# Attention score passes: regrouped row-max tiles, causal/window mask moved from score matmuls to the exponentials, single max buffers and a new set order

A Trainium2 kernel in Tile, reviewed for correctness before it was run.

## The reference

~~~python
import numpy as np
import jax
import jax.numpy as jnp
def _softmax(x, axis=-1):
    return jax.nn.softmax(x, axis=axis)
def _gelu(x):
    return jax.nn.gelu(x, approximate=True)
def _silu(x):
    return jax.nn.silu(x)
def _sigmoid(x):
    return jax.nn.sigmoid(x)
def _layernorm(x, axis=-1, eps=1e-05):
    m = jnp.mean(x, axis=axis, keepdims=True)
    v = jnp.var(x, axis=axis, keepdims=True)
    return (x - m) / jnp.sqrt(v + eps)
def _scatter_add(tgt, idx, src, axis=0):
    return tgt.at[idx].add(src)
def _segment_sum(src, seg, n):
    return jax.ops.segment_sum(src, seg, n)
kernel_name = 'mk_seq_postln_d1_jaxref_r8_f50421'
def setup_inputs(seed: int=0):
    np.random.seed(seed)
    _w = jnp.asarray
    def _L0_attn_setup():
        import jax, jax.numpy as jnp
        import numpy as np
        EMB_DIM = 128
        N_HEADS = 16
        HEAD_DIM = EMB_DIM // N_HEADS
        WINDOW = 128
        B, T = (4, 256)
        key = jax.random.key(seed)
        k1, k2, k3 = jax.random.split(key, 3)
        x = jax.random.normal(k1, (B, T, EMB_DIM), dtype=jnp.float32)
        s1 = 1.0 / np.sqrt(EMB_DIM)
        w_qkv = jax.random.uniform(k2, (3 * EMB_DIM, EMB_DIM), jnp.float32, -s1, s1)
        w_out = jax.random.uniform(k3, (EMB_DIM, EMB_DIM), jnp.float32, -s1, s1)
        return {'x': x, 'w_qkv': w_qkv, 'w_out': w_out}
    _L0_attn_in = _L0_attn_setup()
    def _L0_ffn_setup():
        import jax, jax.numpy as jnp
        import numpy as np
        H = 16
        TOP_K = 2
        EPS = 1e-05
        def _layer_norm(x, g, b):
            m = x.mean(-1, keepdims=True)
            v = ((x - m) ** 2).mean(-1, keepdims=True)
            return (x - m) * jax.lax.rsqrt(v + EPS) * g + b
        def _block(x, ln1_g, ln1_b, ln2_g, ln2_b, w_qkv, w_o, w_gate, w1, b1, w2, b2):
            B, S, D = x.shape
            hd = D // H
            h = _layer_norm(x, ln1_g, ln1_b)
            qkv = h @ w_qkv
            q, k, v = jnp.split(qkv, 3, axis=-1)
            q = q.reshape(B, S, H, hd)
            k = k.reshape(B, S, H, hd)
            v = v.reshape(B, S, H, hd)
            scores = jnp.einsum('bqhd,bkhd->bhqk', q, k) * hd ** (-0.5)
            causal = jnp.tril(jnp.ones((S, S), bool))
            scores = jnp.where(causal, scores, jnp.finfo(scores.dtype).min)
            attn = jax.nn.softmax(scores, axis=-1)
            o = jnp.einsum('bhqk,bkhd->bqhd', attn, v).reshape(B, S, D)
            x_resid = x + o @ w_o
            moe_in = _layer_norm(x_resid, ln2_g, ln2_b)
            N = B * S
            xf = moe_in.reshape(N, D)
            probs = jax.nn.softmax(xf @ w_gate, axis=-1)
            top_w, top_i = jax.lax.top_k(probs, TOP_K)
            top_w = top_w / top_w.sum(-1, keepdims=True)
            E = w1.shape[0]
            out = jnp.zeros_like(xf)
            for e in range(E):
                gate_e = jnp.sum(jnp.where(top_i == e, top_w, 0.0), axis=-1)
                he = jax.nn.gelu(xf @ w1[e] + b1[e])
                out = out + gate_e[:, None] * (he @ w2[e] + b2[e])
            return out.reshape(B, S, D) + x_resid
        key = jax.random.key(seed)
        ks = jax.random.split(key, 12)
        B, S, D, F, E = (8, 64, 128, 512, 8)
        inp = {'x': jax.random.normal(ks[0], (B, S, D), jnp.float32), 'ln1_g': jnp.ones((D,), jnp.float32), 'ln1_b': jnp.zeros((D,), jnp.float32), 'ln2_g': jnp.ones((D,), jnp.float32), 'ln2_b': jnp.zeros((D,), jnp.float32), 'w_qkv': jax.random.normal(ks[1], (D, 3 * D), jnp.float32) * D ** (-0.5), 'w_o': jax.random.normal(ks[2], (D, D), jnp.float32) * D ** (-0.5), 'w_gate': jax.random.normal(ks[3], (D, E), jnp.float32) * D ** (-0.5), 'w1': jax.random.normal(ks[4], (E, D, F), jnp.float32) * D ** (-0.5), 'b1': jnp.zeros((E, F), jnp.float32), 'w2': jax.random.normal(ks[5], (E, F, D), jnp.float32) * F ** (-0.5), 'b2': jnp.zeros((E, D), jnp.float32)}
        return inp
    _L0_ffn_in = _L0_ffn_setup()
    _d = {'L0_attn_x': _L0_attn_in['x'], 'L0_attn_w_qkv': _L0_attn_in['w_qkv'], 'L0_attn_w_out': _L0_attn_in['w_out'], 'L0_ffn_ln1_g': _L0_ffn_in['ln1_g'], 'L0_ffn_ln1_b': _L0_ffn_in['ln1_b'], 'L0_ffn_ln2_g': _L0_ffn_in['ln2_g'], 'L0_ffn_ln2_b': _L0_ffn_in['ln2_b'], 'L0_ffn_w_qkv': _L0_ffn_in['w_qkv'], 'L0_ffn_w_o': _L0_ffn_in['w_o'], 'L0_ffn_w_gate': _L0_ffn_in['w_gate'], 'L0_ffn_w1': _L0_ffn_in['w1'], 'L0_ffn_b1': _L0_ffn_in['b1'], 'L0_ffn_w2': _L0_ffn_in['w2'], 'L0_ffn_b2': _L0_ffn_in['b2']}
    _x0 = _d['L0_attn_x']
    _d['L0_attn_x'] = jax.random.normal(jax.random.fold_in(jax.random.key(seed), 1), (8, 512, 128), dtype=_x0.dtype)
    del _x0
    return _d
def reference(L0_attn_x, L0_attn_w_qkv, L0_attn_w_out, L0_ffn_ln1_g, L0_ffn_ln1_b, L0_ffn_ln2_g, L0_ffn_ln2_b, L0_ffn_w_qkv, L0_ffn_w_o, L0_ffn_w_gate, L0_ffn_w1, L0_ffn_b1, L0_ffn_w2, L0_ffn_b2):
    def _L0_attn_ref(x, w_qkv, w_out):
        import jax, jax.numpy as jnp
        import numpy as np
        EMB_DIM = 128
        N_HEADS = 16
        HEAD_DIM = EMB_DIM // N_HEADS
        WINDOW = 128
        B, T = (4, 256)
        Bs, Ts, C = x.shape
        scale = HEAD_DIM ** (-0.5)
        qkv = x @ w_qkv.T
        qkv = qkv.reshape(Bs, Ts, 3, N_HEADS, HEAD_DIM)
        qkv = jnp.transpose(qkv, (2, 0, 3, 1, 4))
        q, k, v = (qkv[0], qkv[1], qkv[2])
        scores = jnp.einsum('bhtd,bhsd->bhts', q, k) * scale
        i = jnp.arange(Ts)[:, None]
        j = jnp.arange(Ts)[None, :]
        allowed = (j <= i) & (j >= i - WINDOW)
        scores = jnp.where(allowed[None, None], scores, -jnp.inf)
        attn = jax.nn.softmax(scores, axis=-1)
        out = jnp.einsum('bhts,bhsd->bhtd', attn, v)
        out = jnp.transpose(out, (0, 2, 1, 3)).reshape(Bs, Ts, C)
        return out @ w_out.T
    def _L0_ffn_ref(x, ln1_g, ln1_b, ln2_g, ln2_b, w_qkv, w_o, w_gate, w1, b1, w2, b2):
        import jax, jax.numpy as jnp
        import numpy as np
        H = 16
        TOP_K = 2
        EPS = 1e-05
        def _layer_norm(x, g, b):
            m = x.mean(-1, keepdims=True)
            v = ((x - m) ** 2).mean(-1, keepdims=True)
            return (x - m) * jax.lax.rsqrt(v + EPS) * g + b
        def _block(x, ln1_g, ln1_b, ln2_g, ln2_b, w_qkv, w_o, w_gate, w1, b1, w2, b2):
            B, S, D = x.shape
            hd = D // H
            h = _layer_norm(x, ln1_g, ln1_b)
            qkv = h @ w_qkv
            q, k, v = jnp.split(qkv, 3, axis=-1)
            q = q.reshape(B, S, H, hd)
            k = k.reshape(B, S, H, hd)
            v = v.reshape(B, S, H, hd)
            scores = jnp.einsum('bqhd,bkhd->bhqk', q, k) * hd ** (-0.5)
            causal = jnp.tril(jnp.ones((S, S), bool))
            scores = jnp.where(causal, scores, jnp.finfo(scores.dtype).min)
            attn = jax.nn.softmax(scores, axis=-1)
            o = jnp.einsum('bhqk,bkhd->bqhd', attn, v).reshape(B, S, D)
            x_resid = x + o @ w_o
            moe_in = _layer_norm(x_resid, ln2_g, ln2_b)
            N = B * S
            xf = moe_in.reshape(N, D)
            probs = jax.nn.softmax(xf @ w_gate, axis=-1)
            top_w, top_i = jax.lax.top_k(probs, TOP_K)
            top_w = top_w / top_w.sum(-1, keepdims=True)
            E = w1.shape[0]
            out = jnp.zeros_like(xf)
            for e in range(E):
                gate_e = jnp.sum(jnp.where(top_i == e, top_w, 0.0), axis=-1)
                he = jax.nn.gelu(xf @ w1[e] + b1[e])
                out = out + gate_e[:, None] * (he @ w2[e] + b2[e])
            return out.reshape(B, S, D) + x_resid
        return _block(x, ln1_g, ln1_b, ln2_g, ln2_b, w_qkv, w_o, w_gate, w1, b1, w2, b2)
    x = L0_attn_x
    x = _layernorm(x + _L0_attn_ref(x, L0_attn_w_qkv, L0_attn_w_out), axis=-1)
    x = _layernorm(x + _L0_ffn_ref(x, L0_ffn_ln1_g, L0_ffn_ln1_b, L0_ffn_ln2_g, L0_ffn_ln2_b, L0_ffn_w_qkv, L0_ffn_w_o, L0_ffn_w_gate, L0_ffn_w1, L0_ffn_b1, L0_ffn_w2, L0_ffn_b2), axis=-1)
    return x
_drawn_inputs = setup_inputs
def setup_inputs(seed=0):
    import zlib
    import numpy as np
    out = dict(_drawn_inputs(seed))
    spreads = {'L0_ffn_ln1_g': (1.0, 0.2),
     'L0_ffn_ln1_b': (0.0, 0.1),
     'L0_ffn_ln2_g': (1.0, 0.2),
     'L0_ffn_ln2_b': (0.0, 0.1),
     'L0_ffn_b1': (0.0, 0.331),
     'L0_ffn_b2': (0.0, 0.1)}
    factors = {}
    for name, (base, spread) in spreads.items():
        noise = np.random.default_rng([zlib.crc32(name.encode()), seed]).standard_normal(out[name].shape)
        drawn = base * np.exp(spread * noise) if base else spread * noise
        out[name] = jnp.asarray(drawn.astype(out[name].dtype))
    for name, factor in factors.items():
        out[name] = (out[name] * factor).astype(out[name].dtype)
    return out
~~~

## The kernel before

This version passed the check below.

~~~python
from collections import deque
from contextlib import ExitStack
import concourse.bass as bass
import concourse.tile as tile
from concourse import mybir
from concourse.masks import make_identity
from concourse._compat import with_exitstack
F32 = mybir.dt.float32
BF16 = mybir.dt.bfloat16
AF = mybir.ActivationFunctionType
ALU = mybir.AluOpType
AX = mybir.AxisListType
PSUM = bass.MemoryType.PSUM
P = 128
B, S, D = 8, 512, 128
NT = S // P
H, HD = 16, 8
R = 4
HP = 32
E, F = 8, 512
NF = F // P
EPS = 1e-5
NEG = -1e30
SCALE = HD ** -0.5
LAG = 16
@with_exitstack
def attn_moe_kernel(
    ctx: ExitStack,
    tc: tile.TileContext,
    x: bass.AP,
    a_w_qkv: bass.AP,
    a_w_out: bass.AP,
    ln1_g: bass.AP,
    ln1_b: bass.AP,
    ln2_g: bass.AP,
    ln2_b: bass.AP,
    f_w_qkv: bass.AP,
    f_w_o: bass.AP,
    w_gate: bass.AP,
    w1: bass.AP,
    b1: bass.AP,
    w2: bass.AP,
    b2: bass.AP,
    out: bass.AP,
):
    nc = tc.nc
    cp = ctx.enter_context(tc.tile_pool(name="const", bufs=1))
    keep = ctx.enter_context(tc.tile_pool(name="keep", bufs=1))
    ps = ctx.enter_context(tc.tile_pool(name="ps", bufs=2, space=PSUM))
    dram = ctx.enter_context(tc.tile_pool(name="dram", bufs=1, space=bass.MemoryType.DRAM))
    def big(name):
        return ps.tile([P, 2, 512], F32, tag="big", name=name, bufs=2)
    def small(name):
        return ps.tile([P, 512], F32, tag="small", name=name, bufs=4)
    ident = cp.tile([P, P], F32, name="ident")
    make_identity(nc, ident)
    masks = cp.tile([P, 2, 4, P], BF16, name="masks")
    eye = cp.tile([P, 2, HP], BF16, name="eye")
    with tc.tile_pool(name="mload", bufs=1) as ml:
        mask_f = ml.tile([P, 2, 4, P], F32, name="mask_f")
        eye_f = ml.tile([P, 2, HP], F32, name="eye_f")
        nc.gpsimd.memset(mask_f, 0.0)
        nc.gpsimd.memset(eye_f, 0.0)
        for r in range(R):
            g = slice(HP * r, HP * (r + 1))
            nc.gpsimd.affine_select(
                out=mask_f[g, 0], in_=mask_f[g, 0], compare_op=ALU.is_ge, fill=NEG,
                base=0, pattern=[[-HP, 4], [1, P]], channel_multiplier=-1,
            )
            nc.gpsimd.affine_select(
                out=mask_f[g, 1], in_=mask_f[g, 1], compare_op=ALU.is_ge, fill=NEG,
                base=0, pattern=[[HP, 4], [-1, P]], channel_multiplier=1,
            )
            nc.gpsimd.affine_select(
                out=eye_f[g], in_=eye_f[g], compare_op=ALU.not_equal, fill=1.0,
                base=0, pattern=[[0, 2], [-1, HP]], channel_multiplier=1,
            )
        nc.vector.tensor_copy(
            masks.rearrange("p a c m -> p (a c m)"), mask_f.rearrange("p a c m -> p (a c m)")
        )
        nc.vector.tensor_copy(eye.rearrange("p a i -> p (a i)"), eye_f.rearrange("p a i -> p (a i)"))
    GT, LT = 0, 1
    kmask = cp.tile([P, 4], F32, name="kmask")
    nc.vector.tensor_reduce(
        out=kmask, in_=ident.rearrange("p (r v d) -> p v r d", r=R, v=4), axis=AX.XY, op=ALU.add
    )
    augp = cp.tile([P, 4], F32, name="augp")
    nc.vector.tensor_reduce(
        out=augp, in_=ident.rearrange("p (r w d) -> p d w r", r=R, w=4)[:, 0], axis=AX.X, op=ALU.add
    )
    aug = cp.tile([P, 4], F32, name="aug")
    nc.vector.tensor_scalar(aug, augp, -1.0, None, ALU.mult)
    def aug_of(v):
        return (v + 2) % 4
    nhalf = cp.tile([P, NT], F32, name="nhalf")
    nc.gpsimd.memset(nhalf, -0.5)
    rev = cp.tile([P, NT, E], F32, name="rev")
    for e in range(E):
        nc.gpsimd.memset(rev[:, :, e], float(E - e))
    NV = E * NF + 4
    rows = cp.tile([NV, P], F32, name="rows")
    nc.scalar.dma_start(rows[0 : E * NF, :], b1.rearrange("e (c p) -> (e c) p", p=P))
    for i, v in enumerate((ln1_g, ln1_b, ln2_g, ln2_b)):
        nc.scalar.dma_start(rows[E * NF + i : E * NF + i + 1, :], v.rearrange("(o p) -> o p", o=1))
    pr = small("prow")
    nc.tensor.transpose(pr[:, 0:NV], rows, ident[0:NV, 0:NV])
    cols = cp.tile([P, NV], F32, name="cols")
    nc.vector.tensor_copy(cols, pr[:, 0:NV])
    b1_sb = cols[:, 0 : E * NF].rearrange("p (e c) -> p e c", c=NF)
    lnp = cols[:, E * NF : NV]
    wg_sb = cp.tile([P, E], F32, name="wg_sb")
    nc.scalar.dma_start(wg_sb, w_gate)
    b2_sb = cp.tile([E, D], F32, name="b2_sb")
    nc.scalar.dma_start(b2_sb, b2)
    w_in = [cp.tile([P, 3, D], F32, name=f"w_in{L}") for L in range(2)]
    wo = [cp.tile([P, D], F32, name=f"wo{L}") for L in range(2)]
    with tc.tile_pool(name="wload", bufs=1) as wl:
        w0 = wl.tile([P, 4, D], F32, name="w0")
        nc.sync.dma_start(w0[:, 0:3, :], a_w_qkv.rearrange("(c p) d -> p c d", p=P))
        nc.sync.dma_start(w0[:, 3, :], a_w_out)
        nc.scalar.dma_start(w_in[1], f_w_qkv.rearrange("d (c o) -> d c o", c=3))
        nc.scalar.dma_start(wo[1], f_w_o)
        pw = small("pw")
        for c in range(4):
            nc.tensor.transpose(pw[:, c * P : (c + 1) * P], w0[:, c, :], ident)
        nc.vector.tensor_copy(w_in[0].rearrange("p c o -> p (c o)"), pw[:, 0 : 3 * P])
        nc.scalar.copy(wo[0], pw[:, 3 * P : 4 * P])
    xsum = keep.tile([P, B, NT, D], F32, name="xsum")
    xfT = keep.tile([P, B, S], F32, name="xfT")
    w1_sb = keep.tile([P, E, F], F32, name="w1_sb")
    gates_d = dram.tile([B, E, S], F32, name="gates_d")
    def layer_norm(pool, src, dst, name, eng):
        st = pool.tile([P, NT, 6], F32, tag="st", name=f"st_{name}", bufs=2)
        mv = pool.tile([P, NT, 2], F32, tag="mv", name=f"mv_{name}", bufs=2)
        rstd = pool.tile([P, NT], F32, tag="rstd", name=f"rstd_{name}", bufs=2)
        for t in range(NT):
            nc.vector.bn_stats(st[:, t, :], src[:, t, :])
        for t in range(NT):
            nc.vector.bn_aggr(mv[:, t, :], st[:, t, :])
        nc.gpsimd.tensor_scalar(rstd, mv[:, :, 1], EPS, None, ALU.add)
        nc.gpsimd.tensor_tensor(rstd, rstd, nhalf, ALU.pow)
        for t in range(NT):
            eng.tensor_scalar(
                dst[:, t, :], src[:, t, :], mv[:, t, 0:1], rstd[:, t : t + 1],
                ALU.subtract, ALU.mult,
            )
    with tc.tile_pool(name="att", bufs=2) as ap, tc.manual_schedule(
        engines={mybir.EngineType.PE}
    ):
        vbuf = []
        for i in range(2):
            t = ap.tile([P, NT, R, 4, HP], F32, name=f"vbuf{i}", bufs=1)
            nc.gpsimd.memset(t, 0.0)
            for v in range(4):
                c = 16 + v % 2
                nc.gpsimd.memset(t[:, :, :, v, c : c + 1], 1.0)
            vbuf.append(t)
        mxbuf = {}
        for vp in range(2):
            for i in range(2):
                t = ap.tile([P, NT, P], F32, name=f"mxbuf{vp}_{i}", bufs=1)
                nc.gpsimd.memset(t, 0.0)
                mxbuf[vp, i] = t
        xin, x1, actT, osb, qc, kv = {}, {}, {}, {}, {}, {}
        def load_x(b):
            xin[b] = ap.tile([P, NT, D], F32, tag="xin", name=f"xin{b}", bufs=3)
            nc.sync.dma_start(xin[b], x[b].rearrange("(t p) d -> p t d", p=P))
        def pre(L, b, n):
            if L == 0:
                src = xin[b]
            else:
                src = ap.tile([P, NT, D], F32, tag="xh", name=f"xh{b}")
                layer_norm(ap, x1[b], src, f"a{b}", nc.gpsimd)
                yield 5
            pt = small(f"pt{L}_{b}")
            for t in range(NT):
                nc.tensor.transpose(pt[:, t * P : (t + 1) * P], src[:, t, :], ident)
            a = ap.tile([P, S], F32, tag="actT", name=f"actT{L}_{b}")
            if L == 0:
                nc.scalar.copy(a, pt)
            else:
                nc.scalar.activation(a, pt, AF.Identity, bias=lnp[:, 1:2], scale=lnp[:, 0:1])
            yield 2
            pq, pk = small(f"pq{L}_{b}"), small(f"pk{L}_{b}")
            nc.tensor.matmul(pq, w_in[L][:, 0, :], a, start=True, stop=True)
            nc.tensor.matmul(pk, w_in[L][:, 1, :], a, start=True, stop=True)
            q = ap.tile([P, S], F32, tag="qc", name=f"qc{L}_{b}", bufs=3)
            k = ap.tile([P, 4, S], F32, tag="kv", name=f"kv{L}_{b}", bufs=3)
            nc.scalar.copy(q, pq)
            for v in range(4):
                w = aug_of(v)
                nc.scalar.activation(
                    k[:, v, :], pk, AF.Identity, bias=aug[:, w : w + 1], scale=kmask[:, v : v + 1]
                )
            qc[L, b], kv[L, b], actT[L, b] = q, k, a
        def values(L, b, n):
            pv = small(f"pvp{L}_{b}")
            for t in range(NT):
                nc.tensor.matmul(
                    pv[:, t * P : (t + 1) * P], actT[L, b][:, t * P : (t + 1) * P], w_in[L][:, 2, :],
                    start=True, stop=True,
                )
            vd = vbuf[n % 2].rearrange("p t r v c -> p (t r) v c")
            vs = pv.rearrange("p (u i w d) -> p u i w d", i=2, w=2, d=HD)
            for w in range(2):
                nc.vector.tensor_copy(vd[:, :, w::2, HD * w : HD * (w + 1)], vs[:, :, :, w, :])
            osb[L, b] = ap.tile([P, NT, D], F32, tag="osb", name=f"osb{L}_{b}")
        def project(L, b, resid, dst):
            po = small(f"po{L}_{b}")
            for t in range(NT):
                nc.tensor.transpose(po[:, t * P : (t + 1) * P], osb[L, b][:, t, :], ident)
            oT = ap.tile([P, S], F32, tag="oh", name=f"oT{L}_{b}", bufs=3)
            nc.scalar.copy(oT, po)
            yield 2
            py = small(f"py{L}_{b}")
            for t in range(NT):
                nc.tensor.matmul(
                    py[:, t * P : (t + 1) * P], oT[:, t * P : (t + 1) * P], wo[L],
                    start=True, stop=True,
                )
            nc.vector.tensor_tensor(
                dst.rearrange("p t d -> p (t d)"), py, resid.rearrange("p t d -> p (t d)"), ALU.add
            )
        def post0(b):
            r = ap.tile([P, NT, D], F32, tag="r", name=f"r0_{b}", bufs=1)
            yield from project(0, b, xin[b], r)
            x1[b] = ap.tile([P, NT, D], F32, tag="x1", name=f"x1_{b}", bufs=4)
            layer_norm(ap, r, x1[b], f"o{b}", nc.gpsimd)
        def post1(b):
            r = ap.tile([P, NT, D], F32, tag="r", name=f"r1_{b}", bufs=1)
            yield from project(1, b, x1[b], r)
            nc.gpsimd.tensor_tensor(xsum[:, b], x1[b], r, ALU.add)
            xh = ap.tile([P, NT, D], F32, tag="xh", name=f"xm{b}")
            layer_norm(ap, r, xh, f"m{b}", nc.gpsimd)
            yield 6
            pt = small(f"ptm{b}")
            for t in range(NT):
                nc.tensor.transpose(pt[:, t * P : (t + 1) * P], xh[:, t, :], ident)
            nc.scalar.activation(
                xfT[:, b, :], pt, AF.Identity, bias=lnp[:, 3:4], scale=lnp[:, 2:3]
            )
            yield 2
            yield from gating(b)
        def gating(b):
            def g(nm, w=E):
                return ap.tile([P, NT, w], F32, tag=nm, name=f"{nm}{b}", bufs=1)
            def bc(t):
                return t.to_broadcast([P, NT, E])
            pl = small(f"pl{b}")
            for t in range(NT):
                nc.tensor.matmul(
                    pl[:, t * E : (t + 1) * E], xfT[:, b, t * P : (t + 1) * P], wg_sb,
                    start=True, stop=True,
                )
            lg, pr, mx, sm = g("lg"), g("pr"), g("gmx", 1), g("gsm", 1)
            nc.vector.tensor_copy(lg.rearrange("p t e -> p (t e)"), pl[:, 0 : NT * E])
            nc.vector.tensor_reduce(out=mx, in_=lg, axis=AX.X, op=ALU.max)
            nc.vector.tensor_tensor(lg, lg, bc(mx), ALU.subtract)
            nc.scalar.activation(pr, lg, AF.Exp)
            yield 2
            nc.vector.tensor_reduce(out=sm, in_=pr, axis=AX.X, op=ALU.add)
            nc.vector.reciprocal(sm, sm)
            nc.vector.tensor_tensor(pr, pr, bc(sm), ALU.mult)
            cur, tops, hits = pr, [], []
            for k in range(2):
                m, hit, key = g(f"m{k}", 1), g(f"hit{k}"), g(f"key{k}", 1)
                nc.vector.tensor_reduce(out=m, in_=cur, axis=AX.X, op=ALU.max)
                nc.vector.tensor_tensor(hit, cur, bc(m), ALU.is_equal)
                nc.vector.tensor_tensor(hit, hit, rev, ALU.mult)
                nc.vector.tensor_reduce(out=key, in_=hit, axis=AX.X, op=ALU.max)
                nc.vector.tensor_tensor(hit, hit, bc(key), ALU.is_equal)
                tops.append(m)
                hits.append(hit)
                if k == 0:
                    cur = g("rest")
                    nc.vector.scalar_tensor_tensor(cur, hit, -2.0, pr, ALU.mult, ALU.add)
            nc.vector.tensor_tensor(tops[0], tops[0], tops[1], ALU.add)
            nc.vector.reciprocal(tops[0], tops[0])
            nc.vector.tensor_tensor(hits[0], hits[0], hits[1], ALU.add)
            nc.vector.tensor_tensor(pr, pr, hits[0], ALU.mult)
            nc.vector.tensor_tensor(pr, pr, bc(tops[0]), ALU.mult)
            yield 6
            pg = small(f"pg{b}")
            for t in range(NT):
                nc.tensor.transpose(pg[0:E, t * P : (t + 1) * P], pr[:, t, :], ident)
            gT = ap.tile([E, S], F32, tag="gT", name=f"gT{b}")
            nc.vector.tensor_copy(gT, pg[0:E, :])
            nc.sync.dma_start(gates_d[b], gT)
        def a_tiles(L):
            if L == 0:
                return [
                    ([(0, 0, 0, P), (1, P, 0, 2 * P)], [(GT, 0, 2, 2 * P), (LT, P, 1, 0)],
                     [(0, 1, 0, P), (1, 1, P, 2 * P)]),
                    ([(2, 0, P, 2 * P), (3, 2 * P, 2 * P, 2 * P)],
                     [(GT, P, 2, 2 * P), (LT, 0, 2, 2 * P)], [(2, 2, 0, 2 * P)]),
                ]
            return [
                ([(0, 0, 0, P), (1, P, 0, 2 * P)], [(GT, 0, 2, 2 * P)],
                 [(0, 1, 0, P), (1, 1, P, 2 * P)]),
                ([(2, 0, 0, 3 * P)], [(GT, 2 * P, 1, 0)], [(2, 1, 0, 3 * P)]),
                ([(3, 0, 0, 4 * P)], [(GT, 3 * P, 1, 0)], [(3, 1, 0, 4 * P)]),
            ]
        def b_tiles(L):
            if L == 0:
                return [
                    ([(0, 0, 0, 2 * P), (1, 2 * P, P, 2 * P)],
                     [(LT, 0, 2, 2 * P), (GT, P, 2, 2 * P)]),
                    ([(2, 0, 2 * P, 2 * P), (3, 2 * P, 3 * P, P)],
                     [(LT, 0, 2, 2 * P), (GT, P, 1, 0)]),
                ]
            return [
                ([(0, 0, 0, 4 * P)], [(LT, 0, 1, 0)]),
                ([(1, 0, P, 3 * P)], [(LT, 0, 1, 0)]),
                ([(2, 0, 2 * P, 2 * P), (3, 2 * P, 3 * P, P)], [(LT, 0, 2, 2 * P)]),
            ]
        def scores(dst, r, lhs, rhs, parts, masked):
            g = slice(HP * r, HP * (r + 1))
            ops = []
            for n, (blk, c0, o0, w) in enumerate(parts):
                ops.append(lambda blk=blk, c0=c0, o0=o0, w=w, n=n: nc.tensor.matmul(
                    dst[:, c0 : c0 + w], lhs[g, blk * P : (blk + 1) * P], rhs[g, o0 : o0 + w],
                    start=(n == 0), stop=False,
                ))
            for m, (kind, c0, n, step) in enumerate(masked):
                for c in range(4):
                    s0 = c0 + HP * c
                    if n == 1:
                        o, e = dst[:, s0 : s0 + HP], eye[g, 0, :]
                    else:
                        o = dst.rearrange("p (n w) -> p n w", w=step)[:, 0:2, s0 : s0 + HP]
                        e = eye[g]
                    ops.append(lambda o=o, e=e, c=c, kind=kind, last=(
                        m == len(masked) - 1 and c == 3
                    ): nc.tensor.matmul(
                        o, masks[g, kind, c, :], e, start=False, stop=last,
                    ))
            return ops
        class Pair:
            def __init__(self, n, L, b, vp):
                self.L, self.b, self.vp = L, b, vp
                self.name = f"{L}_{b}_{vp}"
                self.vb = vbuf[n % 2]
                self.mx = mxbuf[vp, n % 2]
                self.pt = {}
                nA = len(a_tiles(L))
                self.steps = [(vv, i, pr) for vv in range(2) for i in range(nA) for pr in range(2)]
            def a_ops(self, k):
                vv, i, pr = self.steps[k]
                v = 2 * self.vp + vv
                parts, masked, reds = a_tiles(self.L)[i]
                t = big(f"sa{self.name}_{k}")
                ops = [
                    scores(t[:, j, :], 2 * pr + j, qc[self.L, self.b],
                           kv[self.L, self.b][:, v, :], parts, masked)
                    for j in range(2)
                ]
                def after():
                    c = 8 * aug_of(v)
                    m = self.mx.rearrange("p q (r c) -> p r q c", c=HP)[:, 2 * pr : 2 * pr + 2, :, c]
                    for q0, nq, c0, w in reds:
                        nc.vector.tensor_reduce(
                            out=m[:, :, q0 : q0 + nq],
                            in_=t[:, :, c0 : c0 + w] if nq == 1
                            else t.rearrange("p j (q k) -> p j q k", q=nq),
                            axis=AX.X, op=ALU.max,
                        )
                return ops, after
            def b_ops(self, k):
                vv, i, pr = self.steps[k]
                pr = 1 - pr
                v = 2 * self.vp + vv
                parts, masked = b_tiles(self.L)[i]
                w = parts[-1][1] + parts[-1][3]
                if (vv, i) not in self.pt:
                    self.pt[vv, i] = ap.tile(
                        [P, R, w], F32, tag=f"p{i}_{w}", name=f"p{self.name}_{vv}_{i}",
                        bufs=3 if i < 2 else 2
                    )
                pt = self.pt[vv, i]
                ts = [small(f"sb{self.name}_{k}_{j}") for j in range(2)]
                ops = [
                    scores(ts[j], 2 * pr + j, kv[self.L, self.b][:, v, :], self.qm, parts, masked)
                    for j in range(2)
                ]
                def after():
                    for j in range(2):
                        nc.scalar.activation(
                            pt[:, 2 * pr + j, :], ts[j][:, 0:w], AF.Exp, scale=SCALE
                        )
                return ops, after
            def b_prep(self):
                pm = small(f"pm{self.name}")
                for q in range(NT):
                    nc.tensor.transpose(pm[:, q * P : (q + 1) * P], self.mx[:, q, :], ident)
                self.qm = ap.tile([P, S], F32, tag="qm", name=f"qm{self.name}")
                nc.vector.tensor_tensor(self.qm, pm, qc[self.L, self.b], ALU.add)
            def c(self, vv):
                v = 2 * self.vp + vv
                if vv == 0:
                    self.po = small(f"pc{self.name}")
                for i, (parts, _) in enumerate(b_tiles(self.L)):
                    for n, (kb, c0, q0, w) in enumerate(parts):
                        first = vv == 0 and i == 0 and n == 0
                        last = vv == 1 and kb == NT - 1
                        split = self.L == 0 and vv == 0 and kb > 0 and w > P
                        for o in (0, P) if split else (0,):
                            m = P if split else w
                            for r in range(R):
                                nc.tensor.matmul(
                                    self.po[HP * r : HP * (r + 1), q0 + o : q0 + o + m],
                                    self.vb[:, kb, r, v, :],
                                    self.pt[vv, i][:, r, c0 + o : c0 + o + m],
                                    start=first, stop=last,
                                )
                if vv == 1:
                    self.oT = ap.tile([P, S], F32, tag="oh", name=f"oh{self.name}", bufs=3)
                    nc.scalar.copy(self.oT, self.po)
                    self.pt = None
            def d(self):
                tr = small(f"tr{self.name}")
                for q in range(NT):
                    nc.tensor.transpose(
                        tr[:, q * P : (q + 1) * P], self.oT[:, q * P : (q + 1) * P], ident
                    )
                u = tr.rearrange("p (u c) -> p u c", c=HP)
                rs = ap.tile([P, NT * R, 2, 1], F32, tag="rs", name=f"rs{self.name}")
                nc.vector.reciprocal(rs[:, :, :, 0], u[:, :, 16:18])
                o = osb[self.L, self.b].rearrange("p q (r v d) -> p (q r) v d", r=R, v=4)
                nc.vector.tensor_tensor(
                    o[:, :, 2 * self.vp : 2 * self.vp + 2, :],
                    u[:, :, 0:16].rearrange("p u (v d) -> p u v d", v=2),
                    rs.to_broadcast([P, NT * R, 2, HD]), ALU.mult,
                )
        sets = [(0, 0), (0, 1)]
        for b in range(B):
            if b + 2 < B:
                sets.append((0, b + 2))
            sets.append((1, b))
        pairs, events = [], {}
        def at(t, f):
            events.setdefault(t, []).append(f)
        def run(gen):
            def go(t):
                try:
                    at(t + next(gen), go)
                except StopIteration:
                    pass
            return go
        atiles, t = [], 0
        for n, (L, b) in enumerate(sets):
            n_tiles = len(a_tiles(L)) * 4
            if n > 0:
                at(max(t - (9 if (L, b) == (1, 0) else 13), 0), run(pre(L, b, n)))
            if L == 0 and n > 0:
                at(max(t - 40, 0), lambda _, b=b: load_x(b))
            at(t + 3, lambda _, n=n, L=L, b=b: values(L, b, n))
            for vp in range(2):
                p = Pair(n, L, b, vp)
                pairs.append(p)
                atiles += [(p, k) for k in range(n_tiles)]
                t += n_tiles
                at(t + 1, lambda _, p=p: p.b_prep())
                at(t + LAG, lambda _, p=p: p.c(0))
                at(t + LAG + 1, lambda _, p=p: p.c(1))
                at(t + LAG + 2, lambda _, p=p: p.d())
                if vp == 1:
                    at(t + LAG + 4, run((post0, post1)[L](b)))
        at(20, lambda _: nc.sync.dma_start(w1_sb, w1.rearrange("e d f -> d e f")))
        load_x(0)
        for _ in pre(*sets[0], 0):
            pass
        T = len(atiles)
        t = 0
        while t < T + LAG or any(k >= t for k in events):
            for f in events.pop(t, []):
                f(t)
            lists, afters = [], []
            if t < T:
                p, k = atiles[t]
                o, f = p.a_ops(k)
                lists += o
                afters.append(f)
            if 0 <= t - LAG < T:
                p, k = atiles[t - LAG]
                o, f = p.b_ops(k)
                lists += o
                afters.append(f)
            lists = [deque(o) for o in lists]
            while any(lists):
                for o in lists:
                    if o:
                        o.popleft()()
            for f in afters:
                f()
            t += 1
    with tc.tile_pool(name="moe", bufs=2) as mp:
        w2_sb = mp.tile([P, E, NF, D], F32, name="w2_sb", bufs=1)
        nc.sync.dma_start(w2_sb, w2.rearrange("e (c p) d -> p e c d", p=P))
        def load_gates(b):
            gT = mp.tile([E, S], F32, tag="gTl", name=f"gTl{b}")
            nc.sync.dma_start(gT, gates_d[b])
            gb = mp.tile([P, E * S], F32, tag="gb", name=f"gb{b}")
            nc.sync.dma_start(
                gb, gates_d[b].rearrange("e s -> (e s)").partition_broadcast(P)
            )
            return gT, gb
        def hidden(b, e):
            hT = mp.tile([P, NF, S], F32, tag="hT", name=f"hT{b}_{e}", bufs=3)
            for c2 in range(NF // 2):
                t = big(f"h{b}_{e}_{c2}")
                for j in range(2):
                    c = 2 * c2 + j
                    nc.tensor.matmul(
                        t[:, j, :], w1_sb[:, e, c * P : (c + 1) * P], xfT[:, b, :],
                        start=True, stop=True,
                    )
                for j in range(2):
                    c = 2 * c2 + j
                    nc.scalar.activation(
                        hT[:, c, :], t[:, j, :], AF.Gelu_apprx_tanh, bias=b1_sb[:, e, c : c + 1], scale=1.0
                    )
            return hT
        gates = {0: load_gates(0)}
        hTs = {(0, 0): hidden(0, 0)}
        acc = None
        for b in range(B):
            if b + 1 < B:
                gates[b + 1] = load_gates(b + 1)
            gT, gb = gates.pop(b)
            acc = mp.tile([P, S], F32, tag="acc", name=f"acc{b}")
            pb = small(f"pb{b}")
            nc.tensor.matmul(pb, b2_sb, gT, start=True, stop=True)
            nc.scalar.copy(acc, pb)
            for e in range(E):
                nxt = (b, e + 1) if e + 1 < E else (b + 1, 0)
                if nxt[0] < B:
                    hTs[nxt] = hidden(*nxt)
                hT = hTs.pop((b, e))
                py = small(f"pe{b}_{e}")
                for c in range(NF):
                    nc.tensor.matmul(
                        py, w2_sb[:, e, c, :], hT[:, c, :], start=(c == 0), stop=(c == NF - 1)
                    )
                tmp = mp.tile([P, S], F32, tag="tmp", name=f"tmp{b}_{e}")
                nc.vector.tensor_tensor(tmp, py, gb[:, e * S : (e + 1) * S], ALU.mult)
                nc.gpsimd.tensor_tensor(acc, acc, tmp, ALU.add)
            pt = small(f"pf{b}")
            for t in range(NT):
                nc.tensor.transpose(pt[:, t * P : (t + 1) * P], acc[:, t * P : (t + 1) * P], ident)
            r = mp.tile([P, NT, D], F32, tag="rf", name=f"rf{b}")
            nc.vector.tensor_tensor(
                r.rearrange("p t d -> p (t d)"), pt, xsum[:, b].rearrange("p t d -> p (t d)"), ALU.add
            )
            y = mp.tile([P, NT, D], F32, tag="y", name=f"y{b}")
            layer_norm(mp, r, y, f"f{b}", nc.vector)
            nc.sync.dma_start(out[b].rearrange("(t p) d -> p t d", p=P), y)
_INS = [
    'L0_attn_x', 'L0_attn_w_qkv', 'L0_attn_w_out', 'L0_ffn_ln1_g', 'L0_ffn_ln1_b',
    'L0_ffn_ln2_g', 'L0_ffn_ln2_b', 'L0_ffn_w_qkv', 'L0_ffn_w_o', 'L0_ffn_w_gate',
    'L0_ffn_w1', 'L0_ffn_b1', 'L0_ffn_w2', 'L0_ffn_b2',
]
_OUTS = [((8, 512, 128), 'float32')]
def kernel(**inputs):
    import numpy as _np
    import concourse.bacc as _bacc
    import concourse.tile as _tile
    from concourse import mybir as _mybir
    from concourse.bass_utils import run_bass_kernel_spmd as _run
    nc = _bacc.Bacc("TRN2", target_bir_lowering=False, num_devices=1)
    arrays, args = {}, []
    for name in _INS:
        a = _np.ascontiguousarray(inputs[name])
        arrays[f"in_{name}_dram"] = a
        args.append(nc.dram_tensor(f"in_{name}_dram", a.shape, _mybir.dt.from_np(a.dtype), kind="ExternalInput").ap())
    for i, (shape, dtype) in enumerate(_OUTS):
        dt = _mybir.dt.from_np(_np.dtype(dtype))
        args.append(nc.dram_tensor(f"out_{i}_dram", shape, dt, kind="ExternalOutput").ap())
    with _tile.TileContext(nc) as tc:
        attn_moe_kernel(tc, *args)
    r = _run(nc, [arrays], core_ids=[0])
    got = tuple(r.results[0][f"out_{i}_dram"] for i in range(len(_OUTS)))
    return got[0]
~~~

## The change

The row-max pass now computes all four diagonal blocks in one tile with one batched mask, and the off-diagonal blocks in separate tiles whose maxima go to a side buffer that `b_max` folds in. The probability pass drops its mask matmuls: scores are exponentiated unmasked, then GpSimd zeroes forbidden entries with `affine_select`. Four window-attention sets now run first, and the value, max, context and post steps are spaced further apart so that TensorE waits less. `mxbuf` shrinks to one buffer per head pair and `gT` to one, which pays for a fourth `xin`.

~~~diff
--- before.py
+++ after.py
@@ -54,12 +54,12 @@
         return ps.tile([P, 512], F32, tag="small", name=name, bufs=4)
     ident = cp.tile([P, P], F32, name="ident")
     make_identity(nc, ident)
     masks = cp.tile([P, 2, 4, P], BF16, name="masks")
-    eye = cp.tile([P, 2, HP], BF16, name="eye")
+    eye = cp.tile([P, 4, HP], BF16, name="eye")
     with tc.tile_pool(name="mload", bufs=1) as ml:
         mask_f = ml.tile([P, 2, 4, P], F32, name="mask_f")
-        eye_f = ml.tile([P, 2, HP], F32, name="eye_f")
+        eye_f = ml.tile([P, 4, HP], F32, name="eye_f")
         nc.gpsimd.memset(mask_f, 0.0)
         nc.gpsimd.memset(eye_f, 0.0)
         for r in range(R):
             g = slice(HP * r, HP * (r + 1))
@@ -72,9 +72,9 @@
                 base=0, pattern=[[HP, 4], [-1, P]], channel_multiplier=1,
             )
             nc.gpsimd.affine_select(
                 out=eye_f[g], in_=eye_f[g], compare_op=ALU.not_equal, fill=1.0,
-                base=0, pattern=[[0, 2], [-1, HP]], channel_multiplier=1,
+                base=0, pattern=[[0, 4], [-1, HP]], channel_multiplier=1,
             )
         nc.vector.tensor_copy(
             masks.rearrange("p a c m -> p (a c m)"), mask_f.rearrange("p a c m -> p (a c m)")
         )
@@ -154,17 +154,17 @@
             for v in range(4):
                 c = 16 + v % 2
                 nc.gpsimd.memset(t[:, :, :, v, c : c + 1], 1.0)
             vbuf.append(t)
-        mxbuf = {}
+        mxbuf, mybuf = [], []
         for vp in range(2):
-            for i in range(2):
-                t = ap.tile([P, NT, P], F32, name=f"mxbuf{vp}_{i}", bufs=1)
-                nc.gpsimd.memset(t, 0.0)
-                mxbuf[vp, i] = t
+            t = ap.tile([P, NT, P], F32, name=f"mxbuf{vp}", bufs=1)
+            nc.gpsimd.memset(t, 0.0)
+            mxbuf.append(t)
+            mybuf.append(ap.tile([P, 5, 2 * R], F32, name=f"mybuf{vp}", bufs=1))
         xin, x1, actT, osb, qc, kv = {}, {}, {}, {}, {}, {}
         def load_x(b):
-            xin[b] = ap.tile([P, NT, D], F32, tag="xin", name=f"xin{b}", bufs=3)
+            xin[b] = ap.tile([P, NT, D], F32, tag="xin", name=f"xin{b}", bufs=4)
             nc.sync.dma_start(xin[b], x[b].rearrange("(t p) d -> p t d", p=P))
         def pre(L, b, n):
             if L == 0:
                 src = xin[b]
@@ -282,89 +282,81 @@
             yield 6
             pg = small(f"pg{b}")
             for t in range(NT):
                 nc.tensor.transpose(pg[0:E, t * P : (t + 1) * P], pr[:, t, :], ident)
-            gT = ap.tile([E, S], F32, tag="gT", name=f"gT{b}")
+            gT = ap.tile([E, S], F32, tag="gT", name=f"gT{b}", bufs=1)
             nc.vector.tensor_copy(gT, pg[0:E, :])
             nc.sync.dma_start(gates_d[b], gT)
+        OWN = ([(q, q * P, q * P, P) for q in range(NT)], GT, NT)
         def a_tiles(L):
             if L == 0:
-                return [
-                    ([(0, 0, 0, P), (1, P, 0, 2 * P)], [(GT, 0, 2, 2 * P), (LT, P, 1, 0)],
-                     [(0, 1, 0, P), (1, 1, P, 2 * P)]),
-                    ([(2, 0, P, 2 * P), (3, 2 * P, 2 * P, 2 * P)],
-                     [(GT, P, 2, 2 * P), (LT, 0, 2, 2 * P)], [(2, 2, 0, 2 * P)]),
-                ]
+                return [OWN, ([(q, (q - 1) * P, (q - 1) * P, P) for q in range(1, NT)], LT, 3)]
             return [
-                ([(0, 0, 0, P), (1, P, 0, 2 * P)], [(GT, 0, 2, 2 * P)],
-                 [(0, 1, 0, P), (1, 1, P, 2 * P)]),
-                ([(2, 0, 0, 3 * P)], [(GT, 2 * P, 1, 0)], [(2, 1, 0, 3 * P)]),
-                ([(3, 0, 0, 4 * P)], [(GT, 3 * P, 1, 0)], [(3, 1, 0, 4 * P)]),
+                OWN,
+                ([(3, 0, 0, 3 * P), (1, 3 * P, 0, P)], None, 4),
+                ([(2, 0, 0, 2 * P)], None, 2),
             ]
         def b_tiles(L):
             if L == 0:
                 return [
                     ([(0, 0, 0, 2 * P), (1, 2 * P, P, 2 * P)],
-                     [(LT, 0, 2, 2 * P), (GT, P, 2, 2 * P)]),
+                     [(True, 0, 2), (False, P, 2)]),
                     ([(2, 0, 2 * P, 2 * P), (3, 2 * P, 3 * P, P)],
-                     [(LT, 0, 2, 2 * P), (GT, P, 1, 0)]),
+                     [(True, 0, 2), (False, P, 1)]),
                 ]
             return [
-                ([(0, 0, 0, 4 * P)], [(LT, 0, 1, 0)]),
-                ([(1, 0, P, 3 * P)], [(LT, 0, 1, 0)]),
-                ([(2, 0, 2 * P, 2 * P), (3, 2 * P, 3 * P, P)], [(LT, 0, 2, 2 * P)]),
+                ([(0, 0, 0, 4 * P)], [(True, 0, 1)]),
+                ([(1, 0, P, 3 * P)], [(True, 0, 1)]),
+                ([(2, 0, 2 * P, 2 * P), (3, 2 * P, 3 * P, P)], [(True, 0, 2)]),
             ]
-        def scores(dst, r, lhs, rhs, parts, masked):
+        def scores(dst, r, lhs, rhs, parts, kind=None, n_mask=0):
             g = slice(HP * r, HP * (r + 1))
             ops = []
             for n, (blk, c0, o0, w) in enumerate(parts):
                 ops.append(lambda blk=blk, c0=c0, o0=o0, w=w, n=n: nc.tensor.matmul(
                     dst[:, c0 : c0 + w], lhs[g, blk * P : (blk + 1) * P], rhs[g, o0 : o0 + w],
-                    start=(n == 0), stop=False,
+                    start=(n == 0), stop=(kind is None and n == len(parts) - 1),
                 ))
-            for m, (kind, c0, n, step) in enumerate(masked):
-                for c in range(4):
-                    s0 = c0 + HP * c
-                    if n == 1:
-                        o, e = dst[:, s0 : s0 + HP], eye[g, 0, :]
-                    else:
-                        o = dst.rearrange("p (n w) -> p n w", w=step)[:, 0:2, s0 : s0 + HP]
-                        e = eye[g]
-                    ops.append(lambda o=o, e=e, c=c, kind=kind, last=(
-                        m == len(masked) - 1 and c == 3
-                    ): nc.tensor.matmul(
-                        o, masks[g, kind, c, :], e, start=False, stop=last,
-                    ))
+            for c in range(4 if kind is not None else 0):
+                ops.append(lambda c=c: nc.tensor.matmul(
+                    dst.rearrange("p (n k) -> p n k", k=P)[:, 0:n_mask, HP * c : HP * (c + 1)],
+                    masks[g, kind, c, :], eye[g, 0:n_mask, :], start=False, stop=(c == 3),
+                ))
             return ops
         class Pair:
             def __init__(self, n, L, b, vp):
                 self.L, self.b, self.vp = L, b, vp
                 self.name = f"{L}_{b}_{vp}"
                 self.vb = vbuf[n % 2]
-                self.mx = mxbuf[vp, n % 2]
+                self.mx = mxbuf[vp]
+                self.my = mybuf[vp]
                 self.pt = {}
                 nA = len(a_tiles(L))
                 self.steps = [(vv, i, pr) for vv in range(2) for i in range(nA) for pr in range(2)]
             def a_ops(self, k):
                 vv, i, pr = self.steps[k]
                 v = 2 * self.vp + vv
-                parts, masked, reds = a_tiles(self.L)[i]
+                parts, kind, nb = a_tiles(self.L)[i]
                 t = big(f"sa{self.name}_{k}")
                 ops = [
                     scores(t[:, j, :], 2 * pr + j, qc[self.L, self.b],
-                           kv[self.L, self.b][:, v, :], parts, masked)
+                           kv[self.L, self.b][:, v, :], parts, kind, nb)
                     for j in range(2)
                 ]
                 def after():
-                    c = 8 * aug_of(v)
-                    m = self.mx.rearrange("p q (r c) -> p r q c", c=HP)[:, 2 * pr : 2 * pr + 2, :, c]
-                    for q0, nq, c0, w in reds:
-                        nc.vector.tensor_reduce(
-                            out=m[:, :, q0 : q0 + nq],
-                            in_=t[:, :, c0 : c0 + w] if nq == 1
-                            else t.rearrange("p j (q k) -> p j q k", q=nq),
-                            axis=AX.X, op=ALU.max,
-                        )
+                    u = t.rearrange("p j (n k) -> p j n k", k=P)[:, :, 0:nb, :]
+                    if i == 0:
+                        c = 8 * aug_of(v)
+                        m = self.mx.rearrange("p q (r c) -> p r q c", c=HP)
+                        m = m[:, 2 * pr : 2 * pr + 2, :, c]
+                    else:
+                        m = self.my.rearrange("p n (r c) -> p r n c", c=2)
+                        if i == 1:
+                            m = m[:, 2 * pr : 2 * pr + 2, 0:nb, vv]
+                        else:
+                            m = m[:, 2 * pr : 2 * pr + 2, 4, vv]
+                            u = t[:, :, 0 : 2 * P]
+                    nc.vector.tensor_reduce(out=m, in_=u, axis=AX.X, op=ALU.max)
                 return ops, after
             def b_ops(self, k):
                 vv, i, pr = self.steps[k]
                 pr = 1 - pr
@@ -373,22 +365,46 @@
                 w = parts[-1][1] + parts[-1][3]
                 if (vv, i) not in self.pt:
                     self.pt[vv, i] = ap.tile(
                         [P, R, w], F32, tag=f"p{i}_{w}", name=f"p{self.name}_{vv}_{i}",
-                        bufs=3 if i < 2 else 2
+                        bufs=3 if i < 2 else 2,
                     )
                 pt = self.pt[vv, i]
                 ts = [small(f"sb{self.name}_{k}_{j}") for j in range(2)]
                 ops = [
-                    scores(ts[j], 2 * pr + j, kv[self.L, self.b][:, v, :], self.qm, parts, masked)
+                    scores(ts[j], 2 * pr + j, kv[self.L, self.b][:, v, :], self.qm, parts)
                     for j in range(2)
                 ]
                 def after():
                     for j in range(2):
                         nc.scalar.activation(
                             pt[:, 2 * pr + j, :], ts[j][:, 0:w], AF.Exp, scale=SCALE
                         )
+                    if pr == 0:
+                        for own, c0, n in masked:
+                            if n == 2 and w == 4 * P:
+                                o = pt.rearrange("p r (n k) -> p (r n) k", k=2 * P)
+                                views = [o[:, :, c0 : c0 + P]]
+                            else:
+                                views = [pt[:, :, c : c + P] for c in range(c0, w, 2 * P)[:n]]
+                            s = 1 if own else -1
+                            for o in views:
+                                nc.gpsimd.affine_select(
+                                    out=o, in_=o, compare_op=ALU.is_ge, fill=0.0, base=0,
+                                    pattern=[[0, o.shape[1]], [s, P]], channel_multiplier=-s,
+                                )
                 return ops, after
+            def b_max(self):
+                a = 8 * aug_of(2 * self.vp)
+                mx = self.mx.rearrange("p q (r c e) -> p q r c e", r=R, c=4)
+                mx = mx[:, :, :, a // 8 : a // 8 + 2, 0]
+                my = self.my.rearrange("p n (r c) -> p n r c", c=2)
+                if self.L == 0:
+                    nc.vector.tensor_tensor(mx[:, 1:NT], mx[:, 1:NT], my[:, 0:3], ALU.max)
+                else:
+                    nc.vector.tensor_tensor(mx[:, 1:3], mx[:, 1:3], my[:, 3:5], ALU.max)
+                    for n in range(3):
+                        nc.vector.tensor_tensor(mx[:, 3], mx[:, 3], my[:, n], ALU.max)
             def b_prep(self):
                 pm = small(f"pm{self.name}")
                 for q in range(NT):
                     nc.tensor.transpose(pm[:, q * P : (q + 1) * P], self.mx[:, q, :], ident)
@@ -430,12 +446,12 @@
                     o[:, :, 2 * self.vp : 2 * self.vp + 2, :],
                     u[:, :, 0:16].rearrange("p u (v d) -> p u v d", v=2),
                     rs.to_broadcast([P, NT * R, 2, HD]), ALU.mult,
                 )
-        sets = [(0, 0), (0, 1)]
+        sets = [(0, b) for b in range(4)]
         for b in range(B):
-            if b + 2 < B:
-                sets.append((0, b + 2))
+            if 0 < b and b + 3 < B:
+                sets.append((0, b + 3))
             sets.append((1, b))
         pairs, events = [], {}
         def at(t, f):
             events.setdefault(t, []).append(f)
@@ -449,23 +465,24 @@
         atiles, t = [], 0
         for n, (L, b) in enumerate(sets):
             n_tiles = len(a_tiles(L)) * 4
             if n > 0:
-                at(max(t - (9 if (L, b) == (1, 0) else 13), 0), run(pre(L, b, n)))
+                at(max(t - 13, 0), run(pre(L, b, n)))
             if L == 0 and n > 0:
                 at(max(t - 40, 0), lambda _, b=b: load_x(b))
-            at(t + 3, lambda _, n=n, L=L, b=b: values(L, b, n))
+            at(t + 5, lambda _, n=n, L=L, b=b: values(L, b, n))
             for vp in range(2):
                 p = Pair(n, L, b, vp)
                 pairs.append(p)
                 atiles += [(p, k) for k in range(n_tiles)]
                 t += n_tiles
-                at(t + 1, lambda _, p=p: p.b_prep())
-                at(t + LAG, lambda _, p=p: p.c(0))
-                at(t + LAG + 1, lambda _, p=p: p.c(1))
-                at(t + LAG + 2, lambda _, p=p: p.d())
+                at(t, lambda _, p=p: p.b_max())
+                at(t + 3, lambda _, p=p: p.b_prep())
+                at(t + LAG + 1, lambda _, p=p: p.c(0))
+                at(t + LAG + 3, lambda _, p=p: p.c(1))
+                at(t + LAG + 5, lambda _, p=p: p.d())
                 if vp == 1:
-                    at(t + LAG + 4, run((post0, post1)[L](b)))
+                    at(t + LAG + 7, run((post0, post1)[L](b)))
         at(20, lambda _: nc.sync.dma_start(w1_sb, w1.rearrange("e d f -> d e f")))
         load_x(0)
         for _ in pre(*sets[0], 0):
             pass
~~~

## The check

The check is the build for the chip, then a run in the instruction-level simulator with its race detector on. The run must end, and the outputs must be finite and agree with the reference within bounds. The ways it can end:

A. it passes
B. a data race: two accesses to the same memory (SBUF, PSUM or DRAM) that nothing orders, a PSUM bank conflict among them
C. a semaphore race: a wait that different increments can meet, or an increment or clear that is not ordered with a wait and can change what the wait sees
D. deadlock or hang: instructions wait on each other for ever, whether the build finds the cycle, the simulator stops, or the run times out
E. NaN or inf turns up in an output or on the way
F. wrong values: finite, but they differ from the reference by more than the check allows
G. a read of memory that was never written or still holds another tile's data, or an access out of bounds
H. the build refuses the kernel: no space, an operand or instruction that the hardware rules do not allow, or a check of the builder such as low-precision accumulation
I. the chip stops the program with an error

## The review, before the run

**Row-max coverage.** `OWN` puts query block q against key block q in columns q·128, with GT over four blocks. Layer 0's second tile pairs query q with key block q-1 under LT, which is exactly j ≥ i-128. Layer 1 adds query 3 over keys 0–383, query 1 over keys 0–127, and query 2 over keys 0–255. These land in `my` slots 0–2, 3 and 4. `b_max` folds slots 0:3 into q 1:4 (layer 0), or 3:5 into q 1:3 and 0..2 into q 3 (layer 1). The columns agree: `a // 8 + vv` equals `aug_of(2*vp + vv)`, which is 2,3 for vp=0 and 0,1 for vp=1.

**Uninitialised reads.** `mybuf` has no memset, but layer 0 reads only 0:3 and layer 1 reads 0:5. Every r and vv of those is written by the pair's own steps first. The reductions stop at `0:nb` or `0 : 2 * P`, so unwritten PSUM columns are never read.

**PSUM written-bits.** Only part n=0 has `start`; it clears the bank's bits, as the Trainium skill's "PSUM — Partial Sum Buffer" states, so later parts overwrite and masks add. Each j has its own bank. `stop` falls on the last part when `kind is None`, else on c==3; GT is 0, but the test is `is not None`. The mask operands match at [32, n, 32].

**Masking after exp.** In `pt` the partition is the key and the column is the query. `s = 1` keeps query ≥ key; `s = -1` keeps key ≥ query. Views: w=512 with n=2 gives [P,8,128] at offset 0 or 128. w=384 gives columns 0 and 256 for own with n=2, column 0 alone with n=1, and 128 for the window. The select runs only at remapped `pr == 0`, the second visit, when all four r are written. An unmasked exponent may be positive, but scaled scores have a spread near 1, so exp stays far from overflow.

**Single `mxbuf`/`mybuf`.** `b_max` is at t_end and `b_prep` at t_end+3. The next pair with the same vp starts at t_end+8 or later. `b_ops` first needs `qm` at t_end+8 (8 tiles) or t_end+4 (12 tiles).

**`vbuf`.** Set n-2's last `c(1)` is at t_start(n-1)+19; `values(n)` is at t_start(n)+5, at least t_start(n-1)+21.

**Probability tiles (3 slots).** The next pair's vv=1 is first written at t_end+20 or later, and `c(0)` freed a slot at t_end+17. The pair after that starts at t_end+24 or later, and `c(1)` freed at t_end+19. The two-slot `p2` tag is next wanted at t_end+20 or later, also after `c(0)`.

**Other slots.** Sets start at 0, 16, 32, 48, 64, 88, 104, 128… `xin4` loads at 48, after `xin0`'s last read at 41. `x1_4` is written at 129, after `x1_0`'s last read at 113. `kv` for n+3 is written at t_start(n+1)+21 or later, after its last read at +15. `x1[0]` exists at 41, before `pre(1,0)` at 51. `qm`, `osb`, `xh` and `oh` also free before reuse.

**SBUF.** `mxbuf` saves 4096 bytes per partition; `mybuf` adds 320, `xin` adds 2048, `gT` saves 2048 and `eye` adds 128. The total is smaller than before.

**Least trusted: the `small` PSUM tag.** `po` from `c(0)` is now held over two trips, with four `sb` tiles first written in between. A strict four-slot rotation would make the fourth wait on `po`, whose release comes later in TensorE's fixed order: a deadlock. Slots come from whatever is free, though, so `po` takes one. The other three serve two `sb` tiles per trip, or `pq`/`pk`, whose readers precede the next allocation. At most three are live in program order, so no cycle arises.

**Operands.** The `b_max` operands have three free dimensions, as `d()` already used, and start at partition 0. GpSimd touches only SBUF. All cross-engine edges are ordinary tile accesses.

A 0.83, B 0.02, C 0.01, D 0.06, E 0.01, F 0.03, G 0.01, H 0.03, I 0.00

Forecast: A.

## The result

The version passed the check. It also gave the right result on a Trainium2 chip.

## An earlier try

An earlier version of this change deadlocked:

~~~text
DeadlockException: Deadlock detected!
Tile xin3_390 (needed by I-391, InstDMACopy from kernel.py::168) is waiting for a slot of tag 'xin' of pool 'att' (bufs=3); all of that tag's slots are held by xin0_203, xin1_223, xin2_225.
If the tiles on a line above must be live at the same time, raise bufs= for their tag or give some of them another tag.
  line 597, in kernel: with _tile.TileContext(nc) as tc:
~~~

From that version to this one:

~~~diff
--- before.py
+++ after.py
@@ -155,16 +155,15 @@
                 c = 16 + v % 2
                 nc.gpsimd.memset(t[:, :, :, v, c : c + 1], 1.0)
             vbuf.append(t)
-        mxbuf, mybuf = {}, {}
+        mxbuf, mybuf = [], []
         for vp in range(2):
-            for i in range(2):
-                t = ap.tile([P, NT, P], F32, name=f"mxbuf{vp}_{i}", bufs=1)
-                nc.gpsimd.memset(t, 0.0)
-                mxbuf[vp, i] = t
-                mybuf[vp, i] = ap.tile([P, 5, 2 * R], F32, name=f"mybuf{vp}_{i}", bufs=1)
+            t = ap.tile([P, NT, P], F32, name=f"mxbuf{vp}", bufs=1)
+            nc.gpsimd.memset(t, 0.0)
+            mxbuf.append(t)
+            mybuf.append(ap.tile([P, 5, 2 * R], F32, name=f"mybuf{vp}", bufs=1))
         xin, x1, actT, osb, qc, kv = {}, {}, {}, {}, {}, {}
         def load_x(b):
-            xin[b] = ap.tile([P, NT, D], F32, tag="xin", name=f"xin{b}", bufs=3)
+            xin[b] = ap.tile([P, NT, D], F32, tag="xin", name=f"xin{b}", bufs=4)
             nc.sync.dma_start(xin[b], x[b].rearrange("(t p) d -> p t d", p=P))
         def pre(L, b, n):
             if L == 0:
@@ -328,8 +327,8 @@
                 self.L, self.b, self.vp = L, b, vp
                 self.name = f"{L}_{b}_{vp}"
                 self.vb = vbuf[n % 2]
-                self.mx = mxbuf[vp, n % 2]
-                self.my = mybuf[vp, n % 2]
+                self.mx = mxbuf[vp]
+                self.my = mybuf[vp]
                 self.pt = {}
                 nA = len(a_tiles(L))
                 self.steps = [(vv, i, pr) for vv in range(2) for i in range(nA) for pr in range(2)]
@@ -382,18 +381,17 @@
                         )
                     if pr == 0:
                         for own, c0, n in masked:
-                            if n == 1:
-                                o = pt[:, :, c0 : c0 + P]
-                            elif w == 4 * P:
-                                o = pt.rearrange("p r (n k) -> p (r n) k", k=2 * P)[:, :, c0 : c0 + P]
+                            if n == 2 and w == 4 * P:
+                                o = pt.rearrange("p r (n k) -> p (r n) k", k=2 * P)
+                                views = [o[:, :, c0 : c0 + P]]
                             else:
-                                o = pt.rearrange("p r (n k) -> p r n k", k=P)[:, :, 0:3:2, :]
+                                views = [pt[:, :, c : c + P] for c in range(c0, w, 2 * P)[:n]]
                             s = 1 if own else -1
-                            nc.gpsimd.affine_select(
-                                out=o, in_=o, compare_op=ALU.is_ge, fill=0.0, base=0,
-                                pattern=[[0, x] for x in o.shape[1:-1]] + [[s, P]],
-                                channel_multiplier=-s,
-                            )
+                            for o in views:
+                                nc.gpsimd.affine_select(
+                                    out=o, in_=o, compare_op=ALU.is_ge, fill=0.0, base=0,
+                                    pattern=[[0, o.shape[1]], [s, P]], channel_multiplier=-s,
+                                )
                 return ops, after
             def b_max(self):
                 a = 8 * aug_of(2 * self.vp)
~~~

## Why

**Input tiles.** The earlier try decides this place. Sets `(0,0)` to `(0,3)` take 16 trips each and start at 0, 16, 32 and 48. `load_x(3)` falls in trip 48 − 40 = 8, and `pre(0, 3)` transposes `xin3` in trip 48 − 13 = 35. `post0(0)` starts at 16 + LAG + 7 = 39 and, after `yield 2`, adds `xin[0]` as the residual in trip 41. The last reads of `xin1` and `xin2` fall in trips 57 and 73.

With `bufs=3`, the waiter, the load of `xin3`, comes first in code order. The last read by the holder `xin0` comes later, and the transposes of `xin3` stand between them. PE runs in code order under `tc.manual_schedule`. The load waits for `xin0` to be released, and that release needs the projection matmuls of trip 41. Those stand on PE behind transposes that need `xin3`. The message names exactly these tiles.

With `bufs=4`, `xin3` gets a free slot. Every later load follows its holder's last read: 48 after 41, 88 after 57, 128 after 73, 168 after 89.

**Why four sets lead.** `x1[0]` is made in trip 41 and `pre(1, 0)` runs in trip 64 − 13 = 51. If `(1,0)` were still the fourth set, with its old lead of 9, `pre` would run in trip 39 and find no `x1[0]` (not run).

**One `mxbuf` per head pair.** A pair's `b_max` is at its end, `b_prep` three trips later, and the next pair with the same `vp` starts at least eight trips after that end. The `OWN` reduction rewrites all four query blocks before `b_max` folds into them, so no maximum leaks from an earlier set. The columns for one `vp` are always the same, so the rest keep their memset zeros. One buffer for both values of `vp` would leave stale maxima in the other columns and give wrong scores (not run).

**`qm`.** With 12 tiles, `b_ops` first uses it four trips after the pair's end, and `b_prep` runs at three. A delay of five would find no `self.qm` (not run).

**`vbuf`.** Set n−2 is last read by `c(1)` in trip start(n−1) + 19. `values(n)` comes at start(n−1) + 21 at the earliest. At `t + 2`, behind a 16-trip set, it would be traced before that read, and old probabilities would meet new values: ordered, finite and wrong (not run).

**Masks.** In a score tile only the first part has `start=(n == 0)`. Later blocks find clear bits and overwrite, and the mask matmuls then add. On the chip, a start on every block would clear the earlier blocks' bits, and the mask would replace their scores (not run).

After the exponential, the select sits under `if pr == 0:`, which is the second visit once `pr = 1 - pr` is applied, so all four row groups are written. On the first visit it would read half a tile that was never written. The view test needs `n == 2`: layer 1's first tile is 512 wide with one diagonal block, and the doubled view would also zero part of columns 256–383 (not run).

**PSUM.** `po` spans `c(0)` to `c(1)`, two trips, while up to four `sb` tiles are allocated. It is the only `small` tile that waits for PE work in a later trip. The other three slots are freed by ScalarE or VectorE reads, and the build found no cycle.

**Not settled.** The earlier try shows only its first failure. Whether its strided select views would have passed, and whether the smaller `mxbuf` was needed for space, is not shown. Exponentials are now taken before masking; no run on inputs with much larger scores is shown.

## On a chip

A simulator pass leaves open whether real timing keeps to the orderings it checked; on silicon, for instance, an unguarded bank collision can end with an error status and wrong data, as the Trainium skill's "PSUM — Partial Sum Buffer" states. Here the result reports a right output on a Trainium2 chip, which shows no such harm in that run. How many runs or which other inputs were tried is not shown.

## The review in hindsight

The forecast was right. The deciding step was laying set starts and event offsets on one trip axis and comparing each reuse with the last read it replaces: "`xin4` loads at 48, after `xin0`'s last read at 41". The counts for `vbuf`, the probability tiles, `x1` and `mxbuf` follow the same method and agree with the code.

That line leaves one thing unsaid, which the forecast did not need. It checks the first reuse among four `xin` slots, but not why three would fail: `xin3` is loaded in trip 8 and transposed in trip 35, both before trip 41. The earlier try shows that three slots of this tag deadlock. The review named the `small` PSUM tag as the least trusted place instead, though it did put deadlock first among the failures.

## What to carry to other kernels

When a change reorders work or delays its consumers, recount how many tiles of each tag are live at once, from first write to last read. Where one engine runs in fixed code order, a load that needs a slot freed by later work on that engine deadlocks if earlier work there needs the load. When a buffer is merged or its reader moved, compare the trip of its next write with the trip of its last read: automatic synchronisation keeps code order, and cannot correct a code order that is itself wrong.
